# A change to a kernel

A Trainium2 kernel in raw Bass. Each change is traced through the code before it is run; then its result is given, and at the end why.

## The inputs

From the reference program:

~~~python
kernel_name = 'mk_decoder_preln_d1_seqx_r8_90e990'
~~~

The reference program's inputs, by name, type and shape:

~~~text
x: float32 [1, 1024, 128]
ctx_1024: float32 [1, 6404, 128]
L0_attn_down_w: float32 [128, 64]
L0_attn_down_b: float32 [64]
L0_attn_up_w: float32 [64, 128]
L0_attn_up_b: float32 [128]
L0_attn_norm1_w: float32 [64]
L0_attn_norm2_w: float32 [128]
L0_attn_qkv1_w: float32 [32, 96]
L0_attn_qkv1_b: float32 [96]
L0_attn_proj1_w: float32 [32, 32]
L0_attn_proj1_b: float32 [32]
L0_attn_rpb1: float32 [19, 8]
L0_attn_qkv2_w: float32 [32, 96]
L0_attn_qkv2_b: float32 [96]
L0_attn_proj2_w: float32 [32, 32]
L0_attn_proj2_b: float32 [32]
L0_attn_rpb2: float32 [39, 8]
L0_attn_ffn_w1: float32 [128, 256]
L0_attn_ffn_b1: float32 [256]
L0_attn_ffn_w2: float32 [256, 128]
L0_attn_ffn_b2: float32 [128]
L0_xattn_Wq: float32 [128, 128]
L0_ffn_router_w: float32 [128, 8]
L0_ffn_router_b: float32 [8]
L0_ffn_sw1: float32 [128, 256]
L0_ffn_sb1: float32 [256]
L0_ffn_sw2: float32 [256, 128]
L0_ffn_sb2: float32 [128]
L0_ffn_rw1: float32 [8, 128, 256]
L0_ffn_rb1: float32 [8, 256]
L0_ffn_rw2: float32 [8, 256, 128]
L0_ffn_rb2: float32 [8, 128]
~~~

## The kernel

This version passes the check below. Parts that the changes do not touch are left out, as marked.

~~~python
from contextlib import ExitStack
import concourse.bass as bass
from concourse import mybir
F32 = mybir.dt.float32
F32R = mybir.dt.float32r
BF16 = mybir.dt.bfloat16
ALU = mybir.AluOpType
ACT = mybir.ActivationFunctionType
AX = mybir.AxisListType
P = 128
T = 1024
D = 128
NT = T // P
HALVES = 2
TH = NT // HALVES
CH = T // HALVES
DI = 64
C = DI // 2
HD = 4
HID = 256
NC = HID // P
E = 8
EX = E + 1
QKV = 3 * C
DEEP = 3
MASKED = -(2.0 ** 100)
BRANCHES = (dict(w=10, groups=2, windows=(52, 51)), dict(w=20, groups=4, windows=(27, 25)))
# ... lines 28 to 34 left out
FRONT = -(-max(_b["windows"][0] * _b["w"] - _b["shift"] for _b in BRANCHES) // P)
PARTS = (slice(0, FRONT), slice(FRONT, NT))
BIAS_AT = (BRANCHES[1]["w"] * BRANCHES[1]["nh"] * BRANCHES[1]["w"], 0)
BIAS_SEL = BIAS_AT[0] + BRANCHES[0]["w"] * BRANCHES[0]["nh"] * BRANCHES[0]["w"]
BIAS_COLS = BIAS_SEL + 2 * P
BIAS_LOW, BIAS_MASK, BIAS_ROWS = 32, 64, 65
XCOLS = 640
MARGIN = BRANCHES[1]["shift"]
V_N2, V_B1, V_UPB, V_PB, V_N1, V_EB1 = 0, 1, 3, 4, 5, 7
NV = V_EB1 + EX * NC
R_DB, R_B2, R_RB = 0, DI, DI + D
NR = R_RB + E
K_ROWS = 0
K_COLS = K_ROWS + NR
NK = K_COLS + NV
L_FOLD = 0
L_CAUSAL = L_FOLD + 96
L_ROUTER = L_CAUSAL + P
L_TRI = L_ROUTER + E
L_FFN1 = L_TRI + E * E
L_FFN2 = L_FFN1 + HID
NL = L_FFN2 + HID
def spread(ap, axis, n):
    ap = ap.unsqueeze(axis)
    shape = list(ap.shape)
    shape[axis] = n
    return ap.broadcast_to(shape)
def decoder_layer(nc, x, xT, ctx, first, consts, proj_up, up_w, qkv_w, bias, late, moe_w1, moe_w2,
                  moe_b2, out):
    with ExitStack() as stack:
        def sb(name, shape, dt=F32):
            return stack.enter_context(nc.sbuf_tensor(name, shape, dt))
        def sem(name):
            return stack.enter_context(nc.semaphore(name))
        ps = stack.enter_context(nc.psum_tensor("ps", [P, 8, 512], F32))
# ... lines 70 to 72 left out
        consts_sb = sb("consts_sb", [P, NK])
# ... lines 74 to 122 left out
        bias_sb = ffn_hids[0:BIAS_ROWS].rearrange("p a c n -> p (a c n)")[:, 0:BIAS_COLS]
        hid = sb("hid", [P, DEEP, NC, CH])
        x1 = [sb(f"x1_{h}", [P, TH, D]) for h in range(2)]
        st2 = [sb(f"st2_{h}", [P, TH, 6]) for h in range(2)]
# ... lines 127 to 131 left out
        gT = sb("gT", [P, T])
        v_sb = sb("v_sb", [P, NT, D])
        pr = sb("pr", [P, 2, T])
        prT = sb("prT", [P, 2, T])
        nmx = sb("nmx", [P, NT])
        den = sb("den", [P, NT])
        rden = sb("rden", [P, NT])
        xfT = [sb(f"xfT_{h}", [P, CH]) for h in range(2)]
        mv3 = sb("mv3", [P, NT, 2])
        rstd4 = sb("rstd4", [P, NT])
        lg = [sb(f"lg_{h}", [P, TH, E]) for h in range(2)]
        lmx = [sb(f"lmx_{h}", [P, TH]) for h in range(2)]
        lsum = [sb(f"lsum_{h}", [P, TH]) for h in range(2)]
        gt = [sb(f"gt_{h}", [P, TH, E * E]) for h in range(2)]
        eq = [sb(f"eq_{h}", [P, TH, E * E]) for h in range(2)]
        wts = [sb(f"wts_{h}", [P, TH, EX]) for h in range(2)]
        wT = [sb(f"wT_{h}", [EX, CH]) for h in range(2)]
        acc = sb("acc", [P, NT, D])
        x2 = [acc[:, h * TH:(h + 1) * TH, :] for h in range(2)]
        xT_sb = acc[:].rearrange("p t d -> p (t d)")
        pr_cols = pr[:].rearrange("p a n -> p (a n)")
        ctx_sb = pr_cols[:, 0:T + D]
        ctxT_sb, wqT_sb, wqc = ctx_sb[:, 0:T], ctx_sb[:, T:T + D], pr_cols[:, T + D:T + 2 * D]
        winT = [hid[0:C + 1].rearrange("p a c n -> p (a c n)")[:, 0:HALVES * XCOLS],
                prT[0:C + 1].rearrange("p a n -> p (a n)")[:, 0:HALVES * XCOLS]]
        w1_hi = sb("w1_hi", [P, EX, HID], F32R)
        w1_lo = sb("w1_lo", [P, EX, HID], F32R)
        with ExitStack() as early:
            hT, sq = [None] * HALVES, [None] * HALVES
            for h in range(HALVES):
                hT[h] = early.enter_context(nc.sbuf_tensor(f"hT_{h}", [P, CH], F32))
                sq[h] = early.enter_context(nc.sbuf_tensor(f"sq_{h}", [P, TH, D], F32))
        xf_hi, xf_lo = [None] * HALVES, [None] * HALVES
        for h in range(HALVES):
            xf_hi[h] = sb(f"xf_hi_{h}", [P, CH], F32R)
            xf_lo[h] = sb(f"xf_lo_{h}", [P, CH], F32R)
        ld_down = sem("ld_down")
        ld_x = [sem("ld_x_0"), sem("ld_x_1")]
        ld_xT = [sem("ld_xT_0"), sem("ld_xT_1")]
        ld_vec = sem("ld_vec")
        ld_proj = sem("ld_proj")
        ld_ctx = sem("ld_ctx")
# ... lines 174 to 185 left out
        w1_low_ready = sem("w1_low_ready")
        xf_high_ready = sem("xf_high_ready")
        xf_low_ready = sem("xf_low_ready")
        bias_high = sem("bias_high")
# ... lines 190 to 250 left out
        pT_dve = sem("pT_dve")
        pv_ps = sem("pv_ps")
        x2_ready = sem("x2_ready")
        stats3 = sem("stats3")
        rstd4_ready = sem("rstd4_ready")
        xf_ready = sem("xf_ready")
        xfT_ps = sem("xfT_ps")
        xfT_ready = sem("xfT_ready")
        lg_ps = sem("lg_ps")
        lg_ready = sem("lg_ready")
        lexp_ready = sem("lexp_ready")
        wts_ready = sem("wts_ready")
        wT_ps = sem("wT_ps")
        wT_ready = sem("wT_ready")
        b2_ps = sem("b2_ps")
        moe_h_ps = sem("moe_h_ps")
        moe_h_ready = sem("moe_h_ready")
        moe_ps = sem("moe_ps")
        moe_taken = sem("moe_taken")
        block = stack.enter_context(nc.Block())
        def qkv_bank(b, h):
            return 4 * h + 1 - b
        def window_sum(b, h):
            if b == 0:
                return ps[:, 4 * h + 1:4 * h + 2, 0:400]
            return ps[:, 4 * h + 2:4 * h + 4, 0:400]
        def window_out(b, h):
            return ps[:, 4 * h + 1 - b, 0:(HD + 1) * BRANCHES[b]["w"] * BRANCHES[b]["nh"]]
        def qk_parts(h):
            return HD if h == 0 else 2
        W1_CUTS = 3
        SLOTS = EX + 1
        BIAS_SLOT = 3
        def slot(h, e):
            return h * SLOTS + e + (e >= BIAS_SLOT)
        def slot_bank(n):
            return 2 + n % 2
        XF_PARTS = ((0, 3), (3, 4))
        def halved(b, h):
            return b == 1 or h == 1
        def bank(h, n):
            return 4 * h + n
        def pT_parts(t):
            if t < 4:
                return [("act" if t % 2 else "dve", 0, t + 1)]
            return [("dve", 0, 4), ("act", 4, t + 1)]
        def pT_bank(t, n):
            return 2 if t < TH else 4 if t % 2 == 0 else 5 if (t, n) == (7, 1) else 6
        def value_cols(t):
            return ps[:, bank(t // TH, 3), 0:D]
        def xf_place(t):
            return (4 * (t // TH), t % TH) if t % TH < 3 else (2 if t < TH else 6, 0)
        def pT_count(t, engine):
            return sum(e == engine for u in range(t + 1) for e, _, _ in pT_parts(u))
        def score_at(t, a):
            if t < TH:
                return (t % 2) * 512
            if t % 2 == 0:
                return (4 + a) * 512
            return 6 * 512 if a == 0 else 6 * 512 - P * (t - 3)
        def score_cols(t):
            n = P * (t + 1)
            at = min(score_at(t, a) for a in range(t // 4 + 1))
            return ps[:].rearrange("p b n -> p (b n)")[:, at:at + n]
        def key_at(t, k):
            if t < TH or t % 2 == 0:
                return k * P
            return (k - 4) * P if k >= 4 else (k + t - 3) * P
        def parts_before(t):
            return sum(len(pT_parts(u)) for u in range(t))
        @block.sync
        def _(sp):
            for n, part in enumerate(PARTS):
                cols = slice(part.start * P, part.stop * P)
                sp.dma_start(x_sb[:, part, :], x[:, part, :]).then_inc(ld_x[n], 16)
                sp.dma_start(xT_sb[:, cols], xT[:, cols]).then_inc(ld_xT[n], 16)
            sp.dma_start(consts_sb[:], consts).then_inc(ld_vec, 16)
            sp.dma_start(ctx_sb, ctx).then_inc(ld_ctx, 16)
            sp.dma_start(bias_sb, bias).then_inc(ld_bias, 16)
            sp.dma_start(moe_w1_sb[:], moe_w1).then_inc(ld_w1, 16)
            sp.dma_start(late_sb[:], late).then_inc(ld_late, 16)
            sp.dma_start(moe_w2_sb[:], moe_w2).then_inc(ld_moe, 16)
            sp.dma_start(moe_b2_sb[:], moe_b2).then_inc(ld_moe, 16)
            out_v = out.rearrange("o (t p) d -> (o p) t d", p=P)
            for h in range(HALVES):
                for t in range(TH):
                    sp.wait_ge(moe_taken, slot(h, EX - 1) * TH + t + 1)
                    sp.dma_start(out_v[:, h * TH + t, :], acc[:, h * TH + t, :]).then_inc(stored, 16)
            sp.wait_ge(stored, 16 * NT)
        @block.gpsimd
        def _(pool):
            steps = [0]
            def step(ins):
                steps[0] += 1
                ins.then_inc(pool_step, 1)
            def settle():
                pool.wait_ge(pool_step, steps[0])
# ... lines 348 to 351 left out
            def rstd(dst, src, scale, eps, ready):
                step(pool.tensor_scalar(dst, src, scale, eps, ALU.mult, ALU.add))
                settle()
                pool.tensor_tensor(dst, dst, minus_half[:, 0:dst.shape[1]], ALU.pow).then_inc(ready, 1)
            def rstd0_pow(n):
                pool.wait_ge(stats0, PARTS[n].stop)
                rstd(rstd0[:, PARTS[n]], mv[:, PARTS[n], 1], 1.0, 1e-5, rstd0_ready)
            def xs_begin():
                pool.wait_ge(ld_vec, 16)
                for n in range(2):
                    pool.wait_ge(ld_x[n], 16)
                step(pool.tensor_tensor(xs[:], x_sb[:], spread(rows_sb[:, R_B2:R_B2 + D], 1, NT), ALU.add))
            def xn_tiles():
                pool.wait_ge(rstd0_ready, 2)
                for t in range(NT):
                    pool.tensor_scalar(xn[:, t, :], x_sb[:, t, :], mv[:, t, 0:1], rstd0[:, t:t + 1],
                                       ALU.subtract, ALU.mult).then_inc(xn_ready, 1)
            def rstd1_pow(n):
                pool.wait_ge(ss_ready, n + 1)
                part = PARTS[n]
                pool.tensor_tensor(rstd1[:, part], ss[:, part], minus_half[:, part], ALU.pow).then_inc(rstd1_ready, 1)
            def w1_low(a):
                pool.wait_ge(w1_high_ready, 1)
                if a < 2:
                    pool.wait_ge(qk_ps[1 - a], 1)
                else:
                    pool.wait_ge(qk_ps[1], 2)
                n = EX // W1_CUTS
                e = slice(a * n, (a + 1) * n)
                pool.tensor_tensor(w1_lo[:, e], moe_w1_sb[:, e], w1_hi[:, e].bitcast(F32),
                                   ALU.subtract).then_inc(w1_low_ready, 1)
            def clear():
                pool.memset(ox[1][:], 0.0).then_inc(cleared, 1)
                pool.memset(ox[0][:], 0.0).then_inc(cleared, 1)
                for h in range(HALVES):
                    pool.memset(wts[h][:], 1.0).then_inc(cleared, 1)
            def narrow():
                pool.wait_ge(ld_down, 16)
                pool.tensor_copy(ident16[:], ident).then_inc(casts, 1)
                pool.wait_ge(ld_late, 16)
                pool.tensor_copy(causal16[:], causal_sb).then_inc(casts, 1)
            def rstd2_pow(h):
                pool.wait_ge(ss2_ready, TH * (h + 1))
                rstd(rstd2[h][:], ss2[h][:], 1.0 / D, 1e-6, rstd2_ready)
            def xs_add(h):
                hs = slice(h * TH, (h + 1) * TH)
                pool.wait_ge(xp_ready, h + 1)
                pool.wait_ge(qk_ps[0], 2)
                if h == 0:
                    settle()
                pool.tensor_tensor(xs[:, hs, :], xs[:, hs, :], xp[h][:], ALU.add).then_inc(xs_ready, 1)
            def rstd3_pow(h):
                pool.wait_ge(stats2, TH * (h + 1))
                rstd(rstd3[h][:], mv2[h][:, :, 1], 1.0, 1e-5, rstd3_ready)
            def rstd4_pow(t):
                pool.wait_ge(stats3, t + 1)
                rstd(rstd4[:, t:t + 1], mv3[:, t, 1:2], 1.0, 1e-5, rstd4_ready)
            rstd0_pow(0)
            rstd0_pow(1)
            rstd1_pow(0)
            rstd1_pow(1)
            xs_begin()
            clear()
            narrow()
            w1_low(0)
            w1_low(1)
            xn_tiles()
            rstd2_pow(0)
            w1_low(2)
            xs_add(0)
            rstd3_pow(0)
            xs_add(1)
            rstd2_pow(1)
            rstd4_pow(0)
            rstd4_pow(1)
            rstd4_pow(2)
            rstd4_pow(3)
            rstd3_pow(1)
# ... lines 430 to 433 left out
        def window_part(b, h):
            a, z = BRANCHES[b]["first"]
            cut = BRANCHES[b]["windows"][0] * BRANCHES[b]["w"] - a
            src = ps[0:C, 2 + 2 * b:4 + 2 * b, :].rearrange("p a n -> p (a n)")
            if h == 0:
                return winT[b][0:C, a:a + cut], src[:, 0:cut]
            return winT[b][0:C, XCOLS + z + cut:XCOLS + z + T], src[:, cut:T]
        @block.scalar
        def _(act):
# ... lines 443 to 446 left out
            def downc_copy():
                act.wait_ge(setup_ps, 1)
                act.activation(downc[:], ps[:, 7, 0:DI], ACT.Copy).then_inc(downc_ready, 1)
            def wqc_copy():
                act.wait_ge(wqc_ps, 1)
                act.activation(wqc, ps[:, 7, DI:DI + P], ACT.Copy).then_inc(wqc_ready, 1)
            def half_copy():
                act.wait_ge(ld_down, 16)
                act.activation(half_ident[:], ident, ACT.Copy, scale=0.5).then_inc(half_ready, 1)
            def bias_split():
                act.wait_ge(ld_bias, 16)
                act.activation(bias_parts[:], bias_sb, ACT.Copy).then_inc(bias_high, 1)
            def window_cols(b, h):
                act.wait_ge(win_ps[b], h + 1)
                act.wait_ge(win_clear, 4)
                act.wait_ge(ld_vec, 16)
                dst, src = window_part(b, h)
                act.activation(dst, src, ACT.Copy, scale=cols_sb[0:C, V_N1 + b:V_N1 + b + 1]).then_inc(win_ready[b], 1)
            def qkv_copy(b, h):
                br = BRANCHES[b]
                act.wait_ge(qkv_ps[b], h + 1)
                src = ps[:, qkv_bank(b, h), 0:br["w"] * br["cols"]]
                src = src.rearrange("p (i c h) -> p c i h", i=br["w"], c=3 * HD)
                act.activation(qkv[b][h][:], src, ACT.Copy).then_inc(qkv_act[b], 1)
            def k_copy():
                act.wait_ge(k_ps, 1)
                act.activation(kT[:].rearrange("p (a n) -> p a n", a=2), ps[:, 6:8, :], ACT.Copy).then_inc(k_ready, 1)
            def g_copy():
                act.wait_ge(g_ps, 1)
                act.activation(gT[:].rearrange("p (a n) -> p a n", a=2), ps[:, 6:8, :], ACT.Copy,
                               scale=float(D) ** -0.5).then_inc(g_ready, 1)
            def w1_high():
                act.wait_ge(ld_w1, 16)
                act.activation(w1_hi[:], moe_w1_sb[:], ACT.Copy).then_inc(w1_high_ready, 1)
            def pu_copy():
                act.wait_ge(setup_ps, 2)
                act.wait_ge(cleared, 2)
                for b in range(2):
                    for g in range(4):
                        r = slice(32 * g, 32 * g + 32)
                        act.activation(pu[b][r, g, :], ps[r, 0, 128 * b:128 + 128 * b], ACT.Copy).then_inc(pu_ready, 1)
                act.activation(out_bias[:], ps[:, 0, 256:257], ACT.Identity,
                               bias=cols_sb[:, V_UPB:V_UPB + 1]).then_inc(out_bias_ready, 1)
            def v_copy():
                act.wait_ge(v_ps, 1)
                act.activation(v_sb[:].rearrange("p (a t) d -> p a (t d)", a=2), ps[:, 6:8, :],
                               ACT.Copy).then_inc(v_ready, 1)
            def window_exp(b, h):
                act.wait_ge(sc_ready[b], h + 1)
                act.activation(sc[b], sc[b], ACT.Exp).then_inc(exp_ready[b], 1)
            def ox_copy(b, h):
                br = BRANCHES[b]
                w, n = br["w"], br["nh"] * HD
                act.wait_ge(vn_ready[b], h + 1)
                act.wait_ge(cleared, 4)
                if h:
                    act.wait_ge(ot_ps[b], h)
                for g in range(br["groups"]):
                    r = slice(g * br["slots"], (g + 1) * br["slots"])
                    act.activation(ox[b][r, 0:w, g * n:(g + 1) * n], vn[b][r].rearrange("p (i c) -> p i c", c=n),
                                   ACT.Copy).then_inc(ox_ready[b], 1)
            def ot_copy(b, h):
                act.wait_ge(ot_ps[b], h + 1)
                if h:
                    act.wait_ge(xc_ps[b], h)
                act.activation(ot[b][:], ps[:, bank(h, 1 - b), 0:ot[b].shape[1]], ACT.Copy).then_inc(ot_ready[b], 1)
            def xc20_copy(h):
                br = BRANCHES[1]
                act.wait_ge(xc_ps[1], h + 1)
                n = br["windows"][h]
                at = MARGIN - br["first"][h]
                for a in range(2):
                    src = ps[:, bank(h, 2 + a), :].rearrange("p (i c s) -> p i c s", i=2, s=br["slots"])
                    src = src[:, :, 0:br["chunks"], 0:n]
                    dst = xcT[:, at:at + n * br["w"]].rearrange("p (s c i) -> p i c s", c=br["chunks"], i=4)
                    act.activation(dst[:, 2 * a:2 * a + 2], src, ACT.Identity,
                                   bias=out_bias[:, 0:1]).then_inc(xc20_ready, 1)
            def xp_squares(h):
                act.wait_ge(xp_ready, h + 1)
                for t in range(TH):
                    act.activation(sq[h][:, t, :], xp[h][:, t, :], ACT.Square,
                                   accum_out=ss2[h][:, t:t + 1]).then_inc(ss2_ready, 1)
            def hT_copy(h):
                act.wait_ge(hT_ps, h + 1)
                act.activation(hT[h][:], ps[:, bank(h, 3), :], ACT.Copy,
                               scale=cols_sb[:, V_N2:V_N2 + 1]).then_inc(hT_ready, 1)
            def ffn_gelu(h, c):
                act.wait_ge(ffn_h_ps, h * NC + c + 1)
                act.activation(ffn_hid[h][:, c, :], ps[:, bank(h, c), :], ACT.Gelu,
                               bias=cols_sb[:, V_B1 + c:V_B1 + c + 1]).then_inc(ffn_h_ready, 1)
            def x1T_copy(h):
                act.wait_ge(x1T_ps, h + 1)
                act.activation(x1T[h][:], ps[:, bank(h, 3), :], ACT.Copy).then_inc(x1T_ready, 1)
            def softmax(t):
                h = t // TH
                act.wait_ge(max_ready, t + 1)
                if t >= 2:
                    act.wait_ge(pT_ps, parts_before(t - 1))
                n = P * (t + 1)
                act.activation(pr[:, t % 2, 0:n], score_cols(t), ACT.Exp, bias=nmx[:, t:t + 1],
                               scale=rstd3[h][:, t % TH:t % TH + 1],
                               accum_out=den[:, t:t + 1]).then_inc(p_ready, 1)
            def pT_copy(t):
                for n, (engine, a, z) in enumerate(pT_parts(t)):
                    if engine == "act":
                        act.wait_ge(pT_ps, parts_before(t) + n + 1)
                        if t >= 2:
                            act.wait_ge(pv_ps, t - 1)
                        else:
                            act.wait_ge(qkv_ps[1], HALVES)
                        act.activation(prT[:, t % 2, a * P:z * P], ps[:, pT_bank(t, n), 0:(z - a) * P],
                                       ACT.Copy).then_inc(pT_act, 1)
            def xfT_copy(h, n):
                a, z = XF_PARTS[n]
                act.wait_ge(xfT_ps, h * TH + z)
                at, k = xf_place(h * TH + a)
                act.activation(xfT[h][:, a * P:z * P], ps[:, at, k * P:(k + z - a) * P],
                               ACT.Copy).then_inc(xfT_ready, 1)
            def xf_high(h, n):
                a, z = XF_PARTS[n]
                act.wait_ge(xfT_ps, h * TH + z)
                act.wait_ge(ffn_ps, h + 1)
                at, k = xf_place(h * TH + a)
                act.activation(xf_hi[h][:, a * P:z * P], ps[:, at, k * P:(k + z - a) * P],
                               ACT.Copy).then_inc(xf_high_ready, 1)
            def router_exp(h):
                act.wait_ge(lg_ready, h + 1)
                act.activation(lg[h][:], lg[h][:], ACT.Exp).then_inc(lexp_ready, 1)
            def wT_copy(h):
                act.wait_ge(wT_ps, h + 1)
                act.activation(wT[h][:], ps[0:EX, slot_bank(h * SLOTS + BIAS_SLOT), :], ACT.Copy).then_inc(wT_ready, 1)
            def moe_gelu(h, e, c):
                k = h * EX + e
                act.wait_ge(moe_h_ps, k * NC + c + 1)
                if k >= DEEP:
                    act.wait_ge(moe_ps, k - DEEP + 1)
                else:
                    act.wait_ge(qkv_ps[0], HALVES)
                i = V_EB1 + e * NC + c
                act.activation(hid[:, k % DEEP, c, :], ps[:, c, :], ACT.Gelu,
                               bias=cols_sb[:, i:i + 1]).then_inc(moe_h_ready, 1)
            half_copy()
            downc_copy()
            wqc_copy()
            bias_split()
            k_copy()
            window_cols(0, 0)
            qkv_copy(1, 0)
            window_cols(0, 1)
            w1_high()
            qkv_copy(0, 0)
            window_cols(1, 1)
            window_exp(1, 0)
            pu_copy()
# ... lines 601 to 690 left out
        def _(dve):
            steps = [0]
            def step(ins):
                steps[0] += 1
                ins.then_inc(dve_step, 1)
            def settle():
                dve.wait_ge(dve_step, steps[0])
            def win_margins(b):
                a, z = BRANCHES[b]["first"]
                cut = BRANCHES[b]["windows"][0] * BRANCHES[b]["w"] - a
                dve.memset(winT[b][0:C, 0:a], 0.0)
                dve.memset(winT[b][0:C, a + cut:XCOLS + z + cut], 0.0)
                dve.memset(winT[b][0:C, XCOLS + z + T:2 * XCOLS], 0.0).then_inc(win_clear, 1)
                dve.memset(winT[b][C:C + 1, :], 1.0).then_inc(win_clear, 1)
            def mean_eps():
                step(dve.memset(xi_sq[:, :, DI:DI + 1], 1e-6))
            def x_moments(n):
                part = PARTS[n]
                dve.wait_ge(ld_x[n], 16)
                for t in range(part.start, part.stop):
                    step(dve.bn_stats(st[:, t, :], x_sb[:, t, :]))
                settle()
                for t in range(part.start, part.stop):
                    dve.bn_aggr(mv[:, t, :], st[:, t, :]).then_inc(stats0, 1)
            def xi_squares(n):
                part = PARTS[n]
                tiles = part.stop - part.start
                dve.wait_ge(rstd0_ready, n + 1)
                dve.wait_ge(xi_ps, n + 1)
                dve.wait_ge(ld_vec, 16)
                dve.tensor_tensor(xi[:, part, :], ps[:, 1 - n, 0:tiles * DI].rearrange("p (t n) -> p t n", t=tiles),
                                  spread(rstd0[:, part], 2, DI), ALU.mult).then_inc(xi_taken, 1)
                dve.wait_ge(xi_taken, n + 1)
                step(dve.tensor_tensor(xi[:, part, :], xi[:, part, :], spread(rows_sb[:, R_DB:R_DB + DI], 1, tiles),
                                       ALU.add))
                settle()
                step(dve.scalar_tensor_tensor(xi_sq[:, part, 0:DI], xi[:, part, :], 1.0 / DI, xi[:, part, :],
                                              ALU.mult, ALU.mult))
                settle()
                dve.tensor_reduce(ss[:, part], xi_sq[:, part, :], AX.X, ALU.add).then_inc(ss_ready, 1)
            def xi_norm(n):
                part = PARTS[n]
                dve.wait_ge(ss_ready, n + 1)
                dve.wait_ge(rstd1_ready, n + 1)
                dve.tensor_tensor(xi2[:, part, :], xi[:, part, :], spread(rstd1[:, part], 2, DI),
                                  ALU.mult).then_inc(xin_ready, 1)
            def window_cols20():
                dve.wait_ge(win_clear, 4)
                dve.wait_ge(win_ps[1], 1)
                dst, src = window_part(1, 0)
                dve.tensor_scalar(dst, src, cols_sb[0:C, V_N1 + 1:V_N1 + 2], None, ALU.mult).then_inc(win_ready[1], 1)
            def bias_low():
                dve.wait_ge(bias_high, 1)
                low = slice(BIAS_LOW, BIAS_MASK)
                dve.tensor_tensor(bias_parts[low, 0:BIAS_SEL], bias_sb[low, 0:BIAS_SEL],
                                  bias_parts[low, 0:BIAS_SEL].bitcast(F32), ALU.subtract).then_inc(bias_ready, 1)
            SHAPE = "p (j i h) -> p j i h"
            def window_product(b, h, d):
                br = BRANCHES[b]
                w, nh = br["w"], br["nh"]
                dve.wait_ge(qkv_act[b], h + 1)
                if h:
                    dve.wait_ge(wv_ps[b], h)
                q = qkv[b][h][:, d]
                k = qkv[b][h][:, HD + d]
                product = dve.tensor_tensor(prod[b][:, d, :].rearrange(SHAPE, i=w, h=nh),
                                            spread(q, 1, w), spread(k, 2, w), ALU.mult)
                if qk_parts(h) == HD:
                    product.then_inc(qk_ready[b], 1)
                else:
                    step(product)
            def window_pairs(b, h):
                settle()
                dve.tensor_tensor(prod[b][:, 0:2, :], prod[b][:, 0:2, :], prod[b][:, 2:4, :],
                                  ALU.add).then_inc(qk_ready[b], 1)
            def window_scores(b, h):
                w = BRANCHES[b]["w"]
                dve.wait_ge(qk_ps[b], h + 1)
                scores = window_sum(b, h).rearrange("p a (j r) -> p a j r", j=w // (b + 1))
                rows4 = sc[b].rearrange("p (a j r) -> p a j r", a=b + 1, j=w // (b + 1))
                top = stat[b][:, 0, :]
                step(dve.tensor_reduce(top, scores.rearrange("p a j r -> p r a j"), AX.XY, ALU.max))
                settle()
                dve.tensor_tensor(rows4, scores, spread(spread(top, 1, w // (b + 1)), 1, b + 1),
                                  ALU.subtract).then_inc(sc_ready[b], 1)
            def window_weighted(b, h, d):
                br = BRANCHES[b]
                w, nh = br["w"], br["nh"]
                if d == 0:
                    dve.wait_ge(exp_ready[b], h + 1)
                v = qkv[b][h][:, 2 * HD + d]
                dve.tensor_tensor(prod[b][:, d, :].rearrange(SHAPE, i=w, h=nh), sc[b].rearrange(SHAPE, i=w, h=nh),
                                  spread(v, 2, w), ALU.mult).then_inc(wv_ready[b], 1)
            def value_add(b, h):
                dve.wait_ge(wv_ready[b], HD * (h + 1))
                n = elems[b] // 2
                dve.tensor_tensor(prod[b][:, :, 0:n], prod[b][:, :, 0:n], prod[b][:, :, n:2 * n],
                                  ALU.add).then_inc(va_ready[b], 1)
            def window_values(b, h):
                br = BRANCHES[b]
                w, nh = br["w"], br["nh"]
                dve.wait_ge(wv_ps[b], h + 1)
                values = window_out(b, h).rearrange("p (d r) -> p d r", d=HD + 1)
                step(dve.reciprocal(stat[b][:, 1, :], values[:, HD, :]))
                settle()
                if h:
                    dve.wait_ge(ox_ready[b], br["groups"] * h)
                dve.tensor_tensor(vn[b][:].rearrange("p (r d) -> p d r", d=HD), values[:, 0:HD],
                                  spread(stat[b][:, 1, :], 1, HD), ALU.mult).then_inc(vn_ready[b], 1)
# ... lines 800 to 813 left out
            def xp_add(h):
                hs = slice(h * TH, (h + 1) * TH)
                dve.wait_ge(xc_tok_ps, h + 1)
                dve.wait_ge(xn_ready, TH * (h + 1))
                dve.tensor_tensor(xp[h][:], ps[:, bank(h, 2), :].rearrange("p (t d) -> p t d", t=TH), xn[:, hs, :],
                                  ALU.add).then_inc(xp_ready, 1)
            def xp_norm(h):
                dve.wait_ge(rstd2_ready, h + 1)
                dve.tensor_tensor(sq[h][:], xp[h][:], spread(rstd2[h][:], 2, D), ALU.mult).then_inc(h_ready, 1)
            def moments(src, h, stats):
                for t in range(TH):
                    step(dve.bn_stats(st2[h][:, t, :], src[:, t, :]))
                settle()
                for t in range(TH):
                    dve.bn_aggr(mv2[h][:, t, :], st2[h][:, t, :]).then_inc(stats, 1)
            def x1_moments(h):
                dve.wait_ge(ffn_ps, h + 1)
                dve.wait_ge(xs_ready, h + 1)
                dve.tensor_tensor(x1[h][:], ps[:, bank(h, 2), :].rearrange("p (t d) -> p t d", t=TH),
                                  xs[:, h * TH:(h + 1) * TH, :], ALU.add).then_inc(x1_ready, 1)
                dve.wait_ge(x1_ready, h + 1)
                moments(x1[h], h, stats2)
            def row_max(t):
                h = t // TH
                dve.wait_ge(s_ps, t + 1)
                step(dve.tensor_reduce(nmx[:, t:t + 1], score_cols(t), AX.X, ALU.max, negate=True))
                settle()
                dve.wait_ge(rstd3_ready, h + 1)
                dve.tensor_tensor(nmx[:, t:t + 1], nmx[:, t:t + 1], rstd3[h][:, t % TH:t % TH + 1],
                                  ALU.mult).then_inc(max_ready, 1)
            def pT_copy(t):
                for n, (engine, a, z) in enumerate(pT_parts(t)):
                    if engine == "dve":
                        dve.wait_ge(pT_ps, parts_before(t) + n + 1)
                        if t >= 2:
                            dve.wait_ge(pv_ps, t - 1)
                        else:
                            dve.wait_ge(qkv_ps[1], HALVES)
                        dve.tensor_copy(prT[:, t % 2, a * P:z * P],
                                        ps[:, pT_bank(t, n), 0:(z - a) * P]).then_inc(pT_dve, 1)
            def x2_tile(t):
                h = t // TH
                dve.wait_ge(p_ready, t + 1)
                step(dve.reciprocal(rden[:, t:t + 1], den[:, t:t + 1]))
                settle()
                dve.wait_ge(pv_ps, t + 1)
                dve.scalar_tensor_tensor(x2[h][:, t % TH, :], value_cols(t), rden[:, t:t + 1],
                                         x1[h][:, t % TH, :], ALU.mult, ALU.add).then_inc(x2_ready, 1)
            def x2_moments(t):
                h = t // TH
                dve.wait_ge(x2_ready, t + 1)
                step(dve.bn_stats(st2[h][:, t % TH, :], x2[h][:, t % TH, :]))
                settle()
                dve.bn_aggr(mv3[:, t, :], st2[h][:, t % TH, :]).then_inc(stats3, 1)
            def x2_norm(t):
                h = t // TH
                dve.wait_ge(stats3, t + 1)
                dve.wait_ge(rstd4_ready, t + 1)
                dve.tensor_scalar(xl[h][:, t % TH, :], x2[h][:, t % TH, :], mv3[:, t, 0:1], rstd4[:, t:t + 1],
                                  ALU.subtract, ALU.mult).then_inc(xf_ready, 1)
            def xf_low(h, n):
                a, z = XF_PARTS[n]
                dve.wait_ge(xf_high_ready, 2 * h + n + 1)
                dve.wait_ge(xfT_ready, 2 * h + n + 1)
                dve.tensor_tensor(xf_lo[h][:, a * P:z * P], xfT[h][:, a * P:z * P],
                                  xf_hi[h][:, a * P:z * P].bitcast(F32), ALU.subtract).then_inc(xf_low_ready, 1)
            def router_logits(h):
                dve.wait_ge(lg_ps, h + 1)
                logits = ps[:, bank(h, 3), 0:TH * E].rearrange("p (t e) -> p t e", t=TH)
                step(dve.tensor_tensor(lg[h][:], logits, spread(rows_sb[:, R_RB:R_RB + E], 1, TH), ALU.add))
                settle()
                step(dve.tensor_reduce(lmx[h][:], lg[h][:], AX.X, ALU.max))
                settle()
                dve.tensor_tensor(lg[h][:], lg[h][:], spread(lmx[h][:], 2, E), ALU.subtract).then_inc(lg_ready, 1)
            def router(h):
# ... lines 889 to 892 left out
                settle()
                step(dve.tensor_tensor(lg[h][:], lg[h][:], spread(lmx[h][:], 2, E), ALU.mult))
                settle()
                for op, dst in ((ALU.is_gt, gt[h]), (ALU.is_equal, eq[h])):
                    step(dve.tensor_tensor(dst[:].rearrange("p t (e f) -> p t e f", e=E), spread(lg[h][:], 2, E),
                                           spread(lg[h][:], 3, E), op))
                settle()
                step(dve.tensor_tensor(eq[h][:], eq[h][:], spread(tri_sb, 1, TH), ALU.mult))
                settle()
                step(dve.tensor_tensor(gt[h][:], gt[h][:], eq[h][:], ALU.add))
                settle()
                step(dve.tensor_reduce(eq[h][:, :, 0:E], gt[h][:].rearrange("p t (e f) -> p t e f", e=E), AX.X, ALU.add))
                settle()
                dve.scalar_tensor_tensor(wts[h][:, :, 1:EX], eq[h][:, :, 0:E], 2.0, lg[h][:], ALU.is_lt, ALU.mult)\
                   .then_inc(wts_ready, 1)
            def shared_add(h):
                dve.wait_ge(xf_ready, TH * (h + 1))
                dve.wait_ge(x2_ready, TH * (h + 1))
                dve.wait_ge(moe_ps, h * EX + 1)
                dve.tensor_tensor(x2[h], ps[:, slot_bank(slot(h, 0)), :].rearrange("p (t d) -> p t d", t=TH), x2[h],
                                  ALU.add).then_inc(moe_taken, TH)
            def bias_add(h):
                n = h * SLOTS + BIAS_SLOT
                dve.wait_ge(b2_ps, h + 1)
                dve.wait_ge(moe_taken, n * TH)
                dve.tensor_tensor(x2[h], ps[:, slot_bank(n), :].rearrange("p (t d) -> p t d", t=TH), x2[h],
                                  ALU.add).then_inc(moe_taken, TH)
            def moe_add(h, e):
                n = slot(h, e)
                if e == 1:
                    dve.wait_ge(wts_ready, h + 1)
                dve.wait_ge(moe_taken, n * TH)
                dve.wait_ge(moe_ps, h * EX + e + 1)
                for t in range(TH):
                    g = h * TH + t
                    dve.scalar_tensor_tensor(acc[:, g, :], ps[:, slot_bank(n), t * D:(t + 1) * D], wts[h][:, t, e:e + 1],
                                             acc[:, g, :], ALU.mult, ALU.add).then_inc(moe_taken, 1)
            win_margins(1)
            win_margins(0)
            mean_eps()
            x_moments(0)
            x_moments(1)
            xi_squares(0)
            xi_squares(1)
            xi_norm(0)
            window_cols20()
            bias_low()
            xi_norm(1)
            window_product(1, 0, 0)
            window_product(1, 0, 1)
            window_product(1, 0, 2)
            window_product(1, 0, 3)
            window_product(0, 0, 0)
            window_product(0, 0, 1)
            window_product(0, 0, 2)
            window_product(0, 0, 3)
            window_scores(1, 0)
            window_weighted(1, 0, 0)
            window_weighted(1, 0, 1)
            window_weighted(1, 0, 2)
            window_weighted(1, 0, 3)
            value_add(1, 0)
            window_scores(0, 0)
            window_weighted(0, 0, 0)
            window_weighted(0, 0, 1)
# ... lines 958 to 1060 left out
        def _(pe):
            def mm(dst, lhs, rhs, start=True, stop=True):
                return pe.matmul(dst, lhs, rhs, start=start, stop=stop)
            def idle_columns(n):
                pe.wait_ge(cleared, 1)
                zeros = pu[0][:].rearrange("p i d -> p (i d)")
                for _ in range(n):
                    mm(ps[:, 6, :], zeros[:, 0:P], zeros)
            def centre():
                pe.wait_ge(ld_down, 16)
                mm(ps[:, 7, 0:DI], down_sb[:, DI:DI + P], down_sb[:, 0:DI]).then_inc(setup_ps, 1)
            def query_centre():
                pe.wait_ge(ld_down, 16)
                pe.wait_ge(ld_ctx, 16)
                pe.wait_ge(downc_ready, 1)
                mm(ps[:, 7, DI:DI + P], wqT_sb, down_sb[:, DI:DI + P]).then_inc(wqc_ps, 1)
            def xi_rows(n):
                pe.wait_ge(ld_xT[n], 16)
                pe.wait_ge(downc_ready, 1)
                for t in range(PARTS[n].start, PARTS[n].stop):
                    at = (t - PARTS[n].start) * DI
                    last = mm(ps[:, 1 - n, at:at + DI], xT_sb[:, t * P:(t + 1) * P], downc[:])
                last.then_inc(xi_ps, 1)
            def keys(a):
                pe.wait_ge(ld_ctx, 16)
                pe.wait_ge(downc_ready, 1)
                pe.wait_ge(wqc_ready, 1)
                last = mm(ps[:, 6 + a, :], wqT_sb, ctxT_sb[:, a * 512:(a + 1) * 512])
                if a == 1:
                    last.then_inc(k_ps, 1)
            def channels(b, n):
                pe.wait_ge(xin_ready, n + 1)
                if n:
                    pe.wait_ge(win_ready[b], 1)
                for t in range(PARTS[n].start, PARTS[n].stop):
                    last = pe.transpose(ps[0:C, 2 + 2 * b + t // 4, (t % 4) * P:(t % 4 + 1) * P],
                                        xi2[:, t, b * C:(b + 1) * C], ident)
                last.then_inc(win_ps[b], 1)
            def qkv_rows(b, h, start=0, stop=None):
                br = BRANCHES[b]
                stop = br["w"] if stop is None else stop
                if start == 0:
                    pe.wait_ge(ld_qkvw, 16)
                    pe.wait_ge(win_clear, 4)
                    pe.wait_ge(xi_taken, 2)
                    pe.wait_ge(win_ready[b], h + 1)
                    if h == 1:
                        pe.wait_ge(win_ready[1], 2)
                cols = winT[b][:, h * XCOLS:h * XCOLS + br["slots"] * br["w"]]
                cols = cols.rearrange("p (s i) -> p i s", i=br["w"])
                n, s = br["cols"], br["slots"]
                for i in range(start, stop):
                    for g in range(br["groups"]):
                        last = mm(ps[g * s:(g + 1) * s, qkv_bank(b, h), i * n:(i + 1) * n], cols[:, i, :],
                                  qkvw_sb[:, b, g * n:(g + 1) * n])
                if stop == br["w"]:
                    last.then_inc(qkv_ps[b], 1)
            def scores_side(a):
                pe.wait_ge(k_ready, 1)
                last = mm(ps[:, 6 + a, :], wqc, kT[:, a * 512:(a + 1) * 512])
                if a == 1:
                    last.then_inc(g_ps, 1)
            def proj_up():
                pe.wait_ge(ld_proj, 32)
                pe.wait_ge(ld_vec, 16)
                pe.wait_ge(qkv_act[1], 1)
                for b in range(2):
                    mm(ps[:, 0, 128 * b:128 + 128 * b], projT_sb[:, b, :], up_sb[:, b, :])
                mm(ps[:, 0, 256:257], upb_sb[:], cols_sb[0:DI, V_PB:V_PB + 1]).then_inc(setup_ps, 1)
            def qk_sum(b, h, n):
                banks = window_sum(b, h)
# ... lines 1132 to 1168 left out
            def v_rows():
                pe.wait_ge(g_ready, 1)
                for t in range(NT):
                    last = pe.transpose(ps[:, 6 + t // 4, (t % 4) * P:(t % 4 + 1) * P], kT[:, t * P:(t + 1) * P], ident)
                last.then_inc(v_ps, 1)
            def out_columns(b, h):
# ... lines 1175 to 1180 left out
                for c in range(br["chunks"]):
                    last = mm(ps[:, bank(h, 1 - b), c * s:(c + 1) * s],
                              ox[b][:, 4 * c:4 * c + 4, :].rearrange("p i c -> p (i c)"), fold_ap)
                last.then_inc(ot_ps[b], 1)
            def out_project(b, h):
# ... lines 1186 to 1191 left out
                for i in range(4):
                    cols = (n if i < 2 or br["w"] % 4 == 0 else n - 1) * s
                    last = mm(ps[:, at + i // 2, (i % 2) * 256:(i % 2) * 256 + cols], pu[b][:, i, :], ot[b][:, 0:cols])
                last.then_inc(xc_ps[b], 1)
            def to_tokens(h):
                pe.wait_ge(xc_ready, 4 * (h + 1))
                pe.wait_ge(xc20_ready, 2 * (h + 1))
                for t in range(TH):
                    at = MARGIN + (h * TH + t) * P
                    last = pe.transpose(ps[:, bank(h, 2), t * P:(t + 1) * P], xcT[:, at:at + P], ident)
                last.then_inc(xc_tok_ps, 1)
            def h_columns(h):
                pe.wait_ge(h_ready, h + 1)
                for t in range(TH):
                    last = pe.transpose(ps[:, bank(h, 3), t * P:(t + 1) * P], sq[h][:, t, :], ident)
                last.then_inc(hT_ps, 1)
            def ffn_hidden(h, c):
                pe.wait_ge(hT_ready, h + 1)
                mm(ps[:, bank(h, c), :], ffn_w1_sb[:, c * P:(c + 1) * P], hT[h][:]).then_inc(ffn_h_ps, 1)
            def ffn_output(h):
                pe.wait_ge(xp_ready, h + 1)
                pe.wait_ge(ffn_h_ready, NC * (h + 1))
                for t in range(TH):
                    for c in range(NC):
                        last = mm(ps[:, bank(h, 2), t * D:(t + 1) * D], ffn_hid[h][:, c, t * P:(t + 1) * P],
                                  ffn_w2_sb[:, c, :], start=(c == 0), stop=(c == NC - 1))
                last.then_inc(ffn_ps, 1)
            def x1_columns(h):
                pe.wait_ge(x1_ready, h + 1)
                for t in range(TH):
                    last = pe.transpose(ps[:, bank(h, 3), t * P:(t + 1) * P], x1[h][:, t, :], ident)
                last.then_inc(x1T_ps, 1)
            def scores(t, a=0):
# ... lines 1225 to 1231 left out
                if a == 1 and t > TH:
                    pe.wait_ge(p_ready, t)
                elif t % TH >= 2:
                    pe.wait_ge(p_ready, t - 1)
                    if t > TH:
# ... lines 1237 to 1241 left out
                diagonal = a == t // 4
                last = mm(dst, q, gT[:, a * 512:a * 512 + n], stop=not diagonal)
                if diagonal:
                    last = mm(dst[:, n - P:n], ident16[:], causal16[:], start=False)
                    last.then_inc(s_ps, 1)
            def columns_copied(t, n):
                before = [e for u in range(t) for e, _, _ in pT_parts(u)] + [e for e, _, _ in pT_parts(t)[:n]]
                if before.count("act"):
                    pe.wait_ge(pT_act, before.count("act"))
                if before.count("dve"):
                    pe.wait_ge(pT_dve, before.count("dve"))
            def p_columns(t, n):
                pe.wait_ge(p_ready, t + 1)
                if t % TH == 0:
                    pe.wait_ge(x1_ready, t // TH + 1)
                columns_copied(t, n)
                _, a, z = pT_parts(t)[n]
                for k in range(a, z):
                    last = pe.transpose(ps[:, pT_bank(t, n), (k - a) * P:(k - a + 1) * P],
                                        pr[:, t % 2, key_at(t, k):key_at(t, k) + P], ident)
                last.then_inc(pT_ps, 1)
            def values(t):
                columns_copied(t, len(pT_parts(t)))
                if t == 0:
                    pe.wait_ge(v_ready, 1)
                if t % TH:
                    pe.wait_ge(x2_ready, t)
                for k in range(t + 1):
                    last = mm(value_cols(t), prT[:, t % 2, k * P:(k + 1) * P], v_sb[:, k, :],
                              start=(k == 0), stop=(k == t))
                last.then_inc(pv_ps, 1)
            def xf_columns(t):
                pe.wait_ge(xf_ready, t + 1)
                if t == 0:
                    pe.wait_ge(p_ready, TH - 1)
                elif t == TH:
                    columns_copied(NT - 1, 0)
                elif t % TH == TH - 1:
                    columns_copied(t, len(pT_parts(t)))
                at, n = xf_place(t)
                pe.transpose(ps[:, at, n * P:(n + 1) * P], xl[t // TH][:, t % TH, :], ident).then_inc(xfT_ps, 1)
            def router_logits(h):
                pe.wait_ge(xfT_ready, 2 * (h + 1))
                pe.wait_ge(ld_late, 16)
                for t in range(TH):
                    last = mm(ps[:, bank(h, 3), t * E:(t + 1) * E], xfT[h][:, t * P:(t + 1) * P], router_sb)
                last.then_inc(lg_ps, 1)
            def weight_rows(h):
                n = h * SLOTS + BIAS_SLOT
                pe.wait_ge(wts_ready, h + 1)
                pe.wait_ge(moe_taken, (n - 1) * TH)
                for t in range(TH):
                    last = pe.transpose(ps[0:EX, slot_bank(n), t * P:(t + 1) * P], wts[h][:, t, :], ident)
                last.then_inc(wT_ps, 1)
            def expert_bias(h):
                pe.wait_ge(wT_ready, h + 1)
                pe.wait_ge(ld_moe, 32)
                for t in range(TH):
                    last = mm(ps[:, slot_bank(h * SLOTS + BIAS_SLOT), t * D:(t + 1) * D], wT[h][:, t * P:(t + 1) * P],
                              moe_b2_sb[:])
                last.then_inc(b2_ps, 1)
            def hidden(h, e, c):
                k = h * EX + e
                if e == 0:
                    pe.wait_ge(xf_high_ready, 2 * (h + 1))
                    pe.wait_ge(xfT_ready, 2 * (h + 1))
                if k == 0:
                    pe.wait_ge(w1_low_ready, W1_CUTS)
                    pe.wait_ge(p_ready, TH)
                else:
                    pe.wait_ge(moe_h_ready, NC * (k - 1) + c + 1)
                cols = slice(c * P, (c + 1) * P)
                mm(ps[:, c, :], w1_hi[:, e, cols], xf_hi[h][:], stop=False)
                mm(ps[:, c, :], w1_lo[:, e, cols], xf_hi[h][:], start=False, stop=False)
                if e == 0:
                    pe.wait_ge(xf_low_ready, 2 * (h + 1))
                mm(ps[:, c, :], w1_hi[:, e, cols], xf_lo[h][:], start=False).then_inc(moe_h_ps, 1)
            def output(h, e):
                k, n = h * EX + e, slot(h, e)
                pe.wait_ge(moe_h_ready, NC * (k + 1))
                if n == 0:
                    pe.wait_ge(xfT_ready, 2)
                    pe.wait_ge(ld_moe, 32)
                elif n == 1:
                    pe.wait_ge(lg_ready, 1)
                else:
                    pe.wait_ge(moe_taken, TH * (n - 1))
                for t in range(TH):
                    for c in range(NC):
                        last = mm(ps[:, slot_bank(n), t * D:(t + 1) * D], hid[:, k % DEEP, c, t * P:(t + 1) * P],
                                  moe_w2_sb[:, e, c, :], start=(c == 0), stop=(c == NC - 1))
                last.then_inc(moe_ps, 1)
            centre()
            xi_rows(0)
            query_centre()
            xi_rows(1)
            keys(0)
            keys(1)
            channels(1, 0)
            channels(0, 0)
            scores_side(0)
            qkv_rows(1, 0)
            scores_side(1)
            channels(0, 1)
            qkv_rows(0, 0)
            qk_sum(1, 0, 0)
            qk_sum(1, 0, 1)
            qk_sum(1, 0, 2)
            channels(1, 1)
            qk_sum(1, 0, 3)
            qk_sum(0, 0, 0)
            qk_sum(0, 0, 1)
            proj_up()
            qkv_rows(1, 1, 0, 10)
            qkv_rows(1, 1, 10)
            qk_sum(0, 0, 2)
            qk_sum(0, 0, 3)
            v_rows()
            qkv_rows(0, 1)
            value_sum(1, 0)
            value_sum(0, 0)
# ... lines 1363 to 1489 left out
def kernel(**inputs):
# ... lines 1491 to 1495 left out
    def attn(name):
        return a["L0_attn_" + name]
    def moe(name):
        return a["L0_ffn_" + name]
    def grouped(n, groups):
        w = np.concatenate([attn(f"qkv{n}_w"), attn(f"qkv{n}_b")[None]], 0)
        return w.reshape(C + 1, 3, groups, -1, HD).transpose(0, 2, 1, 4, 3).reshape(C + 1, QKV)
# ... lines 1503 to 1524 left out
    slot = np.arange(P)
    fold = np.concatenate([slot[:, None] % br["slots"] == np.arange(br["slots"]) for br in BRANCHES], 1).astype(f)
    tri = np.tile(np.tril(np.ones((E, E), f), -1).reshape(1, -1), (P, 1))
    causal = np.triu(np.full((P, P), MASKED, f), 1)
    w2 = np.concatenate([moe("sw2")[None], moe("rw2")], 0)
    arrays = {
# ... lines 1531 to 1534 left out
        "consts": np.concatenate([np.tile(rows, (P, 1)), cols], 1),
        "proj_up": np.stack([np.stack([np.tile(attn(f"proj{n}_w").T, (1, 4)) for n in (1, 2)], 1),
# ... lines 1537 to 1548 left out
    args = {n: nc.dram_tensor("in_" + n, v.shape, F32, kind="ExternalInput").ap() for n, v in arrays.items()}
    out = nc.dram_tensor("out", (1, T, D), F32, kind="ExternalOutput").ap()
# ... lines 1551 to 1554 left out
~~~

## The check

Each version is built for the chip and then run in the instruction-level simulator with its race detector on. The run must end, and the outputs must be finite and agree with the reference within bounds. A version can fail by a data race, a semaphore race, a deadlock, NaN or inf, wrong values, a read of memory that it has not written, or a refusal by the build. The simulator fills memory that was never written with NaN and refuses most reads of bytes that still belong to an earlier tile.

## Change 1, to the kernel above

~~~diff
--- before.py
+++ after.py
@@ -266,6 +266,7 @@
         moe_h_ps = sem("moe_h_ps")
         moe_h_ready = sem("moe_h_ready")
         moe_ps = sem("moe_ps")
+        last_ps = sem("last_ps")
         moe_taken = sem("moe_taken")
         block = stack.enter_context(nc.Block())
         def qkv_bank(b, h):
@@ -285,6 +286,11 @@
             return h * SLOTS + e + (e >= BIAS_SLOT)
         def slot_bank(n):
             return 2 + n % 2
+        LAST = (HALVES - 1, EX - 1)
+        def output_cols(h, e, t):
+            if (h, e) == LAST:
+                return ps[:, 4 + t, 0:D]
+            return ps[:, slot_bank(slot(h, e)), t * D:(t + 1) * D]
         XF_PARTS = ((0, 3), (3, 4))
         def halved(b, h):
             return b == 1 or h == 1
@@ -324,7 +330,8 @@
                 cols = slice(part.start * P, part.stop * P)
                 sp.dma_start(x_sb[:, part, :], x[:, part, :]).then_inc(ld_x[n], 16)
                 sp.dma_start(xT_sb[:, cols], xT[:, cols]).then_inc(ld_xT[n], 16)
-            sp.dma_start(consts_sb[:], consts).then_inc(ld_vec, 16)
+                if n == 0:
+                    sp.dma_start(consts_sb[:], consts).then_inc(ld_vec, 16)
             sp.dma_start(ctx_sb, ctx).then_inc(ld_ctx, 16)
             sp.dma_start(bias_sb, bias).then_inc(ld_bias, 16)
             sp.dma_start(moe_w1_sb[:], moe_w1).then_inc(ld_w1, 16)
@@ -407,8 +414,8 @@
                 pool.wait_ge(stats3, t + 1)
                 rstd(rstd4[:, t:t + 1], mv3[:, t, 1:2], 1.0, 1e-5, rstd4_ready)
             rstd0_pow(0)
+            rstd1_pow(0)
             rstd0_pow(1)
-            rstd1_pow(0)
             rstd1_pow(1)
             xs_begin()
             clear()
@@ -922,20 +929,23 @@
                 if e == 1:
                     dve.wait_ge(wts_ready, h + 1)
                 dve.wait_ge(moe_taken, n * TH)
-                dve.wait_ge(moe_ps, h * EX + e + 1)
+                if (h, e) != LAST:
+                    dve.wait_ge(moe_ps, h * EX + e + 1)
                 for t in range(TH):
                     g = h * TH + t
-                    dve.scalar_tensor_tensor(acc[:, g, :], ps[:, slot_bank(n), t * D:(t + 1) * D], wts[h][:, t, e:e + 1],
+                    if (h, e) == LAST:
+                        dve.wait_ge(last_ps, t + 1)
+                    dve.scalar_tensor_tensor(acc[:, g, :], output_cols(h, e, t), wts[h][:, t, e:e + 1],
                                              acc[:, g, :], ALU.mult, ALU.add).then_inc(moe_taken, 1)
             win_margins(1)
             win_margins(0)
             mean_eps()
             x_moments(0)
+            xi_squares(0)
             x_moments(1)
-            xi_squares(0)
-            xi_squares(1)
             xi_norm(0)
             window_cols20()
+            xi_squares(1)
             bias_low()
             xi_norm(1)
             window_product(1, 0, 0)
@@ -1324,23 +1334,31 @@
                     pe.wait_ge(ld_moe, 32)
                 elif n == 1:
                     pe.wait_ge(lg_ready, 1)
+                elif (h, e) == LAST:
+                    pe.wait_ge(x2_ready, NT)
+                    pe.wait_ge(wts_ready, HALVES)
+                    pe.wait_ge(xfT_ready, 2 * HALVES)
+                    pe.wait_ge(xf_high_ready, 2 * HALVES)
                 else:
                     pe.wait_ge(moe_taken, TH * (n - 1))
                 for t in range(TH):
                     for c in range(NC):
-                        last = mm(ps[:, slot_bank(n), t * D:(t + 1) * D], hid[:, k % DEEP, c, t * P:(t + 1) * P],
+                        last = mm(output_cols(h, e, t), hid[:, k % DEEP, c, t * P:(t + 1) * P],
                                   moe_w2_sb[:, e, c, :], start=(c == 0), stop=(c == NC - 1))
-                last.then_inc(moe_ps, 1)
+                    if (h, e) == LAST:
+                        last.then_inc(last_ps, 1)
+                    elif t == TH - 1:
+                        last.then_inc(moe_ps, 1)
             centre()
             xi_rows(0)
+            xi_rows(1)
             query_centre()
-            xi_rows(1)
             keys(0)
             keys(1)
             channels(1, 0)
             channels(0, 0)
+            qkv_rows(1, 0)
             scores_side(0)
-            qkv_rows(1, 0)
             scores_side(1)
             channels(0, 1)
             qkv_rows(0, 0)
~~~

### Trace

1. The diff, hunk by hunk.
- New semaphore `last_ps`.
- `LAST = (1, 8)`. `output_cols` gives `ps[:, 4 + t, 0:D]` for it (banks 4 to 7), else the old slot columns in bank 2 or 3.
- Sync: the `consts_sb` DMA (`ld_vec`) moves between part 0 and part 1.
- Pool: `rstd1_pow(0)` moves ahead of `rstd0_pow(1)`.
- `moe_add`: LAST drops the `moe_ps` wait and waits `last_ps` t+1 per tile.
- Vector calls: `xi_squares(0)` goes before `x_moments(1)`; `xi_squares(1)` goes after `window_cols20`.
- `output`: LAST waits `x2_ready` 8, `wts_ready` 2, `xfT_ready` 4, `xf_high_ready` 4, and increments `last_ps` four times instead of `moe_ps` once.
- Tensor calls: `xi_rows(1)` before `query_centre`; `qkv_rows(1, 0)` before `scores_side(0)`.

2. Sync. Is `ld_vec` incremented once? `if n == 0` holds on one trip, so it ends at 16, as every `wait_ge(ld_vec, 16)` expects. `consts_sb` is its own tensor. The sync queue has no wait before the loads, so nothing there can block.

3. Pool against Vector at the start, for a cycle. Vector: `x_moments(0)` raises `stats0` to `PARTS[0].stop`; pool's `rstd0_pow(0)` waits exactly that and makes `rstd0_ready` 1. `xi_squares(0)` waits `rstd0_ready` 1, `xi_ps` 1 and `ld_vec` 16, then makes `xi_taken` 1 and `ss_ready` 1. Pool's `rstd1_pow(0)` waits `ss_ready` 1. Vector's `x_moments(1)` waits only for `ld_x[1]` and lifts `stats0` to 8, so `rstd0_pow(1)` runs next. `xi_norm(0)` needs `rstd1_ready` 1, already supplied. The chain moves on.

4. Same-engine data in that new order. `mean_eps` writes the last column of `xi_sq` through `step`; the `settle()` ahead of the `tensor_reduce` in `xi_squares(0)` covers it, since `steps[0]` counts it. `x_moments(1)` touches part 1 of `st` and `mv`; `xi_squares(0)` touches part 0 of the xi buffers. On pool, `minus_half` is set up in left-out lines, but `rstd0_pow(0)` with its `settle()` still comes before `rstd1_pow(0)`, which reads no `rstd0`. Its input `ss` is ordered by the semaphore.

5. `window_cols20` ahead of `xi_squares(1)`. It reads `cols_sb` with no `ld_vec` wait of its own. Did Vector wait already? Yes, in `xi_squares(0)`. It waits `win_ps[1]` 1, from `channels(1, 0)`, which needs `xin_ready` 1 from `xi_norm(0)`, still earlier. Before that, the tensor queue holds `centre`, both `xi_rows`, `query_centre` and the keys; these need only DMAs, `downc_ready` and `wqc_ready`. ScalarE supplies both from `downc_copy` and `wqc_copy`, ahead of `bias_split`. No cycle.

6. `xi_squares(1)` then waits `rstd0_ready` 2 and `xi_ps` 2, both reachable. Its bank is 0 (`1 - n`). The next writer of bank 0 is `qkv_rows(1, 0)` (`qkv_bank(1, 0)` = 0). That one waits `xi_taken` 2, incremented by the very read of bank 0, so the late read is protected. Channels write banks 2 to 5, so they never needed `xi_taken` 2. `channels(1, 1)` rewrites bank 5 only after `win_ready[1]` 1.

7. Tensor reorder. `xi_rows(1)` writes bank 0 while ScalarE may read bank 7; `xi_rows` waits `downc_ready` anyway. `query_centre` then writes bank 7 columns 64 to 191 after `downc_ready`, and `keys` waits `wqc_ready`, so bank 7 has no new overlap.

8. `qkv_rows(1, 0)` ahead of `scores_side(0)`. Does anything released by `qkv_ps[1]` overwrite what `scores_side(0)` reads? It reads `wqc` and `kT[:, 0:512]`. `scores_side(1)` already ran after `qkv_rows(1, 0)` and reads the same `wqc`, while `kT` is read again by `v_rows`. So both buffers had to outlive this point already. Bank 6 was read by `k_copy`, covered by `k_ready`; `g_copy` waits `g_ps`, issued by side 1 after side 0, and the Trainium skill's TensorE page states that matmuls complete in program order. ScalarE's `k_copy`, `window_cols(0, 0)`, `qkv_copy(1, 0)` need `k_ps`, `win_ps[0]`, `qkv_ps[1]`, whose producers all lie in that order on the tensor queue.

9. LAST slot: `slot(1, 8)` = 10 + 8 + 1 = 19, formerly bank 3. Now t = 0, 1, 2, 3 goes to banks 4, 5, 6, 7. The dropped wait `moe_taken` 72 guarded bank 3 against the reader of slot 17. LAST no longer writes bank 3, so that guard has no object.

10. Earlier users of banks 4 to 7, half 1:
- `xfT_copy` and `xf_high` on ScalarE read bank 4 (tiles 4 to 6) and bank 6 (tile 7). Each increments once per part, two parts per half, so counts 4 and 4 mean all are done.
- `value_cols` in bank 7 is read by `x2_tile`; `x2_ready` 8 closes it.
- Probability columns in banks 4, 5, 6: `values(7)` waits `columns_copied(7, 2)`, so every copy is finished before this queue gets here.
- Scores: `row_max` and `softmax` precede `x2_ready` through `p_ready`.
- Router logits in bank 7, `bank(1, 3)`: read by Vector before `lg_ready` 2; the router's `wts_ready` 2 follows in the same queue.
Nothing from the window or FFN phase survives past x2.

11. LAST pipelining. t = 0: two matmuls into bank 4, `start` then accumulate, `last_ps` 1; Vector reads bank 4 while bank 5 is written. t = 2: `last_ps` 3, bank 6. t = 3: `last_ps` 4, bank 7 is read only then. The PSUM page bars two engines from one bank and quadrant; each read here is in a completed bank. Each `start=True` clears bits in its own bank only. The operand remains fp32 in PSUM, one PSUM input.

12. Can the new waits hang? `wts_ready` 2 is already waited by `moe_add(1, 1)`, and the earlier `output(1, 7)` (slot 18) waited `moe_taken` 68, past slot 11, where that add lies. The other counts feed earlier hidden matmuls. `hid` for k = 17 is guarded by `moe_h_ready` 36.

13. The missing `moe_ps` increment. It now ends at 17. Printed waits: `moe_gelu` needs at most 17 - 3 + 1 = 15, `shared_add(1)` 10, `moe_add(1, 7)` 17. All are met. `moe_taken` still counts 4 for slot 19, giving 80, so the last store wait 19*4 + 4 = 80 passes. `acc` before LAST is guarded by `moe_taken` 76.

14. Left-out lines in the aliasing table, router and the tail call lists cannot be checked; no printed line conflicts. The riskiest new access is the LAST write into banks 4 to 7, closed by `pe.wait_ge(x2_ready, NT)`, `wts_ready`, `xfT_ready` and `xf_high_ready` at full counts. The next riskiest, bank 0's late read, is closed by `pe.wait_ge(xi_taken, 2)`. The forecast is a pass.

Verdict before the run: it passes the check (chance of passing: 91 in 100).

### Result

The version passed the check.

## Why change 1 passed

A near version failed with a data race:

~~~text
PsumBankConflict: PSUM bank conflict (core 0): DVE READ(ps) and the earlier PE WRITE(ps) both use PSUM bank 2, partitions 0-31, and nothing orders them: the earlier instruction is PE instruction #529 and engine DVE is only synchronized with PE instructions through #523.
Prior Instruction I-1820 :  PE Matmult out=[dt.float32@ps_set+1408:[[4096, 128], [1, 128]]] in=[dt.float32@moe_w2_sb_set+896:[[2304, 128], [1, 128]], dt.float32@hid_set+896:[[3072, 128], [1, 128]]] start_tensor_calc=False stop_tensor_calc=True tile_size=(128, 128) tile_position=(0, 0)  update:S[moe_ps]++1
[cut]
~~~

From that version to this one (the hunks that bear on the fault; 2 others are left out):

~~~diff
--- before.py
+++ after.py
@@ -267,4 +267,5 @@
         moe_h_ready = sem("moe_h_ready")
         moe_ps = sem("moe_ps")
+        last_ps = sem("last_ps")
         moe_taken = sem("moe_taken")
         block = stack.enter_context(nc.Block())
@@ -286,4 +287,9 @@
         def slot_bank(n):
             return 2 + n % 2
+        LAST = (HALVES - 1, EX - 1)
+        def output_cols(h, e, t):
+            if (h, e) == LAST:
+                return ps[:, 4 + t, 0:D]
+            return ps[:, slot_bank(slot(h, e)), t * D:(t + 1) * D]
         XF_PARTS = ((0, 3), (3, 4))
         def halved(b, h):
@@ -924,8 +930,11 @@
                     dve.wait_ge(wts_ready, h + 1)
                 dve.wait_ge(moe_taken, n * TH)
+                if (h, e) != LAST:
+                    dve.wait_ge(moe_ps, h * EX + e + 1)
                 for t in range(TH):
                     g = h * TH + t
-                    dve.wait_ge(moe_ps, TH * (h * EX + e) + t + 1)
-                    dve.scalar_tensor_tensor(acc[:, g, :], ps[:, slot_bank(n), t * D:(t + 1) * D], wts[h][:, t, e:e + 1],
+                    if (h, e) == LAST:
+                        dve.wait_ge(last_ps, t + 1)
+                    dve.scalar_tensor_tensor(acc[:, g, :], output_cols(h, e, t), wts[h][:, t, e:e + 1],
                                              acc[:, g, :], ALU.mult, ALU.add).then_inc(moe_taken, 1)
             win_margins(1)
@@ -1326,19 +1335,27 @@
                 elif n == 1:
                     pe.wait_ge(lg_ready, 1)
+                elif (h, e) == LAST:
+                    pe.wait_ge(x2_ready, NT)
+                    pe.wait_ge(wts_ready, HALVES)
+                    pe.wait_ge(xfT_ready, 2 * HALVES)
+                    pe.wait_ge(xf_high_ready, 2 * HALVES)
                 else:
                     pe.wait_ge(moe_taken, TH * (n - 1))
                 for t in range(TH):
                     for c in range(NC):
-                        last = mm(ps[:, slot_bank(n), t * D:(t + 1) * D], hid[:, k % DEEP, c, t * P:(t + 1) * P],
+                        last = mm(output_cols(h, e, t), hid[:, k % DEEP, c, t * P:(t + 1) * P],
                                   moe_w2_sb[:, e, c, :], start=(c == 0), stop=(c == NC - 1))
-                    last.then_inc(moe_ps, 1)
+                    if (h, e) == LAST:
+                        last.then_inc(last_ps, 1)
+                    elif t == TH - 1:
+                        last.then_inc(moe_ps, 1)
             centre()
             xi_rows(0)
             xi_rows(1)
             query_centre()
+            keys(0)
+            keys(1)
             channels(1, 0)
-            keys(0)
             channels(0, 0)
-            keys(1)
             qkv_rows(1, 0)
             scores_side(0)
~~~

The place most easily broken is Vector reading an output tile while TensorE still writes into the same bank. The near version did that. It incremented `moe_ps` after each tile, and `moe_add` waited only `TH * (h * EX + e) + t + 1` while all four tiles shared `slot_bank(n)`.

The message fits. Offset 1408 is bank 2, columns 384 to 511, so tile t = 3. The weight offset 896 is e = 3, c = 1. PE #529 is that group's eighth matmul, and #523 is its second, the last of t = 0. Vector had therefore waited only for tile 0. The columns are disjoint, but the bank and quadrants are the same.

The rule is stated by both the message and the Trainium skill's PSUM page: order two engines by bank and quadrant, not by address.

Here every group but the last increments `moe_ps` only at `t == TH - 1`, and `moe_add` waits for `h * EX + e + 1` before its first read. Only LAST is handed over per tile, and `return ps[:, 4 + t, 0:D]` gives each tile its own bank, 4 to 7. Each bank is complete before `last_ps` reaches t + 1. Earlier users of those banks are closed by `x2_ready` 8, `wts_ready` 2, `xfT_ready` 4 and `xf_high_ready` 4. A chip run is not run.

The trace in hindsight. The forecast was right. Step 11 decided it: one completed bank per read, cited from the PSUM page. Steps 10 and 13 closed the earlier users of banks 4 to 7 and the `moe_ps` count of 17. The doubt that step 14 left on the aliasing table, router and tail call lists is settled for the simulator by the pass. Step 4 rested on unseen setup of `minus_half`, and step 12 on the tail call order.

To carry over. When a handover between TensorE and a reader of PSUM is split from one per group to one per tile, check that each tile has its own bank, or that TensorE waits for the reader before it writes the next tile into the same bank and quadrant, and that every earlier reader of the newly used banks has been waited for.
